# A change to a kernel

A Trainium2 kernel in raw Bass for eight cores. Each change is traced through the code before it is run; then its result is given, and at the end why.

## The inputs

From the reference program:

~~~python
kernel_name = 'mk_conv_seq_d1_conv_nchw256_8d740e'
_drawn_inputs = setup_inputs
def setup_inputs(seed: int = 0):
    np.random.seed(seed)
    _w = jnp.asarray
    def _rec_inputs():
        import jax
        import jax.numpy as jnp
        _gk = jax.random.key(seed)
        x = -0.0002091 + 1 * jax.random.normal(jax.random.fold_in(_gk, 1), (32, 256, 56, 56), jnp.float32)
        return x
    x = _rec_inputs()
    def _L0_conv_setup():
        import jax, jax.numpy as jnp
        import numpy as np
        B, C, H, W = (32, 256, 56, 56)
        WS = 7
        NH = 4
        DH = 64
        CMID = 256
        EPS = 1e-05
        def _depthwise(x, w):
            return jax.lax.conv_general_dilated(x, w, window_strides=(1, 1), padding='SAME', feature_group_count=x.shape[1], dimension_numbers=('NCHW', 'OIHW', 'NCHW'))
        key = jax.random.key(seed)
        ks = jax.random.split(key, 12)
        return {'x': jax.random.normal(ks[0], (B, C, H, W), jnp.float32), 'bn_gamma': jnp.ones((C,), jnp.float32), 'bn_beta': jnp.zeros((C,), jnp.float32), 'bn_mean': jnp.zeros((C,), jnp.float32), 'bn_var': jnp.ones((C,), jnp.float32), 'w_qk': jax.random.normal(ks[1], (2 * C, C), jnp.float32) * 0.05, 'w_v': jax.random.normal(ks[2], (CMID, C), jnp.float32) * 0.05, 'w_conv3': jax.random.normal(ks[3], (CMID, 1, 3, 3), jnp.float32) * 0.1, 'w_conv5': jax.random.normal(ks[4], (CMID, 1, 5, 5), jnp.float32) * 0.1, 'w_conv7': jax.random.normal(ks[5], (CMID, 1, 7, 7), jnp.float32) * 0.1, 'attn_w': jax.random.uniform(ks[6], (1, CMID, 1, 1), jnp.float32), 'c3_w': jax.random.uniform(ks[7], (1, CMID, 1, 1), jnp.float32), 'c5_w': jax.random.uniform(ks[8], (1, CMID, 1, 1), jnp.float32), 'c7_w': jax.random.uniform(ks[9], (1, CMID, 1, 1), jnp.float32), 'w_proj': jax.random.normal(ks[10], (C, CMID), jnp.float32) * 0.05}
    _L0_conv_all = _L0_conv_setup()
    _L0_conv_in = {k: v for k, v in _L0_conv_all.items() if k in ('bn_gamma', 'bn_beta', 'bn_mean', 'bn_var', 'w_qk', 'w_v', 'w_conv3', 'w_conv5', 'w_conv7', 'attn_w', 'c3_w', 'c5_w', 'c7_w', 'w_proj', )}
    del _L0_conv_all
    return {
        "x": x,
        "L0_conv_bn_gamma": _L0_conv_in["bn_gamma"],
        "L0_conv_bn_beta": _L0_conv_in["bn_beta"],
        "L0_conv_bn_mean": _L0_conv_in["bn_mean"],
        "L0_conv_bn_var": _L0_conv_in["bn_var"],
        "L0_conv_w_qk": _L0_conv_in["w_qk"],
        "L0_conv_w_v": _L0_conv_in["w_v"],
        "L0_conv_w_conv3": _L0_conv_in["w_conv3"],
        "L0_conv_w_conv5": _L0_conv_in["w_conv5"],
        "L0_conv_w_conv7": _L0_conv_in["w_conv7"],
        "L0_conv_attn_w": _L0_conv_in["attn_w"],
        "L0_conv_c3_w": _L0_conv_in["c3_w"],
        "L0_conv_c5_w": _L0_conv_in["c5_w"],
        "L0_conv_c7_w": _L0_conv_in["c7_w"],
        "L0_conv_w_proj": _L0_conv_in["w_proj"],
    }
def setup_inputs(seed=0):
    import zlib
    import numpy as np
    out = dict(_drawn_inputs(seed))
    spreads = {'L0_conv_bn_gamma': (1.0, 0.2),
     'L0_conv_bn_beta': (0.0, 0.1),
     'L0_conv_bn_mean': (0.0, 0.1),
     'L0_conv_bn_var': (1.0, 0.2)}
    factors = {}
    for name, (base, spread) in spreads.items():
        noise = np.random.default_rng([zlib.crc32(name.encode()), seed]).standard_normal(out[name].shape)
        drawn = base * np.exp(spread * noise) if base else spread * noise
        out[name] = jnp.asarray(drawn.astype(out[name].dtype))
    for name, factor in factors.items():
        out[name] = (out[name] * factor).astype(out[name].dtype)
    return out
~~~

## The kernel

This version passes the check below. Parts that the changes do not touch are left out, as marked.

~~~python
from contextlib import ExitStack
import concourse.bass as bass
from concourse import mybir
ALU = mybir.AluOpType
ACT = mybir.ActivationFunctionType
F32 = mybir.dt.float32
F16 = mybir.dt.float16
AX_X = mybir.AxisListType.X
NCORES = 8
P = 128
WS = 7
T = WS * WS
DH = 64
EPS = 1e-5
def window_attention_block(nc, x, w_qk_t, w_v_t, w_proj_t, bn, taps_in, out):
    B, C, HW = x.shape
    H = W = 56
    N1, N2 = H // WS, W // WS
    KC = C // P
    ROW = N2 * T
    PAD = ROW + DH - T
    PAIRS = N2 // 2
    CP = P
    T2 = 2 * T
    BANK = 512
    WB = BANK // P
    NW = N1 * N2
    CB = BANK // NW
    CSTEPS = CP // (2 * CB)
    YW = 4
    SCALE = float(DH) ** -0.5
    G2 = 13
    UP = 64.0
    UP_OUT = 8.0
    PASSES = ((0, 0), (0, 1), (1, 0))
    NP = len(PASSES)
    QUARTERS = ((0, 0), (1, 1), (0, 1), (1, 0))
    TAP_GROUPS = -(-T // WB)
    WARM_UP = 28
    ctx = ExitStack()
    with ctx:
        def sb(name, shape, dt=F32):
            return ctx.enter_context(nc.sbuf_tensor(name, shape, dt))
        def sem(name):
            return ctx.enter_context(nc.semaphore(name))
        ps = ctx.enter_context(nc.psum_tensor("ps", [P, 8, BANK], F32))
        QKB, VB, SB, OB = 0, 2, 4, 6
        QK_ORDER = (2, 3, 0, 1)
        CONVB, CONVB_LAST = (QKB, SB, QKB, SB, OB, QKB, OB, SB), (QKB, SB, VB, QKB, SB, VB, OB, SB)
        CTB = (OB, QKB)
        def conv_banks(i):
            return CONVB if i + 1 < B else CONVB_LAST
        xb = sb("xb", [P, 2, KC, HW])
        xf = sb("xf", [P, 2, KC, ROW])
        xn = sb("xn", [P, 2, 2, KC, N2, DH], F16)
        q = sb("q", [P, 2, KC, PAD], F16)
        k = sb("k", [P, 2, KC, ROW], F16)
        kd_flat = sb("kd", [P, 2 * KC * 2 * ROW], F16)
        vc = sb("vc", [P, NW * CP])
        O = sb("O", [P, 2, N1, ROW])
        taps = sb("taps", [P, 2 * CP * T2 + P - T2], F16)
        Pn = sb("Pn", [P, PAIRS, KC, 2, T])
        ph = sb("ph", [P, 2, 2, PAIRS // 2, KC, 2, DH], F16)
        pt = sb("pt", [P, 2, 2 * PAIRS * KC // 2, P], F16)
        xc_flat = sb("xc", [P, 2 * 2 * 2 * ROW], F16)
        mx = sb("mx", [P, 2, N2])
        sm = sb("sm", [P, 2, N2])
        rs = sb("rs", [P, 2, N2])
        wqk = sb("wqk", [P, 2, KC, 2 * C], F16)
        wv = sb("wv", [P, 2, KC, 2, CP], F16)
        wp = sb("wp", [P, 2, 2, C], F16)
        ident = sb("ident", [P, P])
        zero = sb("zero", [P, 1])
        bnp = sb("bnp", [P, 4, KC])
        bna = sb("bna", [P, 5, KC])
        consts = sb("consts", [P, 2, KC])
        aw = sb("aw", [P, 2])
        ones = sb("ones", [P, 1])
        warm = sb("warm", [P, 1])
        kd = kd_flat[:].rearrange("p (e u o w t) -> p u o e w t", u=2, o=KC, e=2, t=T)
        kd_rows = kd_flat[:].rearrange("p (e u o t) -> p e u o t", u=2, o=KC, e=2)
        xc = xc_flat[:].rearrange("p (u r e t) -> p u r e t", u=2, r=2, e=2)
        NS, NF = WS * G2 * WS, 2 * C
        shift = xc_flat[0:T, 0:NS].rearrange("p (c a b) -> p c a b", a=G2, b=WS)
        weff_flat = xc_flat[0:T, NS:NS + NF].rearrange("p (u c) -> p u c", u=2)
        weff = xc_flat[0:T, NS:NS + NF].rearrange("p (u o e d) -> p u o e d", u=2, o=KC, e=2)
        stage, used = O[:].rearrange("p e r t -> p (e r t)"), [0]
        def staged(n, parts=P):
            used[0] += n
            return stage[0:parts, used[0] - n:used[0]]
        NQ, NV = KC * 2 * C, KC * 2 * CP
        w_in = staged(NQ + NV + 2 * C)
        NK = KC * (T + 25 + 9 + 3) + 2
# ... lines 94 to 105 left out
        pads_zero = sem("pads_zero")
# ... lines 107 to 128 left out
        x_second = sem("x_second_rows_loaded")
        x_loaded = sem("x_loaded")
        stored = sem("stored")
        xf_ready = sem("xf_ready")
        xn_hi = sem("xn_hi")
        xn_lo = sem("xn_lo")
        qk_done = sem("qk_done")
        qk_hi = sem("qk_hi")
        qk_lo = sem("qk_lo")
        k_spread = sem("k_spread")
        v_done = sem("v_done")
        v_hi = sem("v_hi")
        v_lo = sem("v_lo")
        s_done = sem("s_done")
        max_ready = sem("max_ready")
        s_read = sem("s_read")
        exp_ready = sem("exp_ready")
        sum_ready = sem("sum_ready")
        rec_ready = sem("rec_ready")
        p_ready = sem("p_ready")
        p_hi = sem("p_hi")
        p_lo = sem("p_lo")
        p_turned = sem("p_turned")
        pv_done = sem("pv_done")
        o_read = sem("o_read")
        conv_done = sem("conv_done")
# ... lines 155 to 162 left out
        res_done = sem("res_done")
        R1, R2, R4 = N1, 2 * N1, 4 * N1
        C2 = 2 * CSTEPS
        XC_POOL = 5
        XC_VECTOR = N1 - XC_POOL
        def xc_pool(i):
            return XC_POOL if i + 1 < B else 0
        x_v = x.rearrange("b (k p) n -> b p k n", p=P)
        out_v = out.rearrange("b (k p) n -> b p k n", p=P)
        def rows_of(t, lo, hi, a=slice(0, WS)):
            return t.rearrange("p (a i w) -> p a i w", a=WS, i=N1)[:, a, lo:hi]
        EARLY, LATE = 2 * KC, KC
        def pixels(t, r):
            v = t.rearrange("p (a i b j) -> p i j a b", a=WS, i=N1, b=WS, j=N2)
            return v[:, r]
        def tokens(t):
            return t.rearrange("p (j t) -> p j t", t=T)
        Pw = Pn[:, :, :, :, 0:T].rearrange("p (b r) o e k -> p b (r o e) k", b=2)
        S = ps[:, SB:SB + 2, 0:ROW].rearrange("p b (g k) -> p b g k", k=T)
        vq = vc[:].bitcast(F16).rearrange("p (u x c y) -> p u x c y", u=2, x=NW // YW, y=YW)
        conv = vc[0:T2].rearrange("p (h x c y) -> p h x c y", h=2, x=NW // YW, y=YW // 2)
        tap_cols = taps[:, 0:2 * CP * T2].rearrange("p (u c k) -> p u c k", u=2, c=CP)
        taps_f32 = taps[:].bitcast(F32)
        TAP_WORDS = (2 * CP * T2 + P - T2) // 2
        DVE_CLEARS, ACT_CLEARS = TAP_WORDS // 8, 2 * (TAP_WORDS // 8)
        CLEAR = TAP_WORDS // 16
        def qk_parts(u, g):
            src = ps[:, (QKB, QKB + 1, VB, VB + 1)[g], 0:ROW]
            h = QK_ORDER[g]
            return (q[:, u, h, 0:ROW] if h < KC else k[:, u, h - KC]), src
        def wqk_half(half, u):
            n = slice((1 - half) * C, (2 - half) * C)
            return wqk[:, u, :, n], w_in[:, 0:NQ].rearrange("p (k n) -> p k n", k=KC)[:, :, n]
        def window(n):
            return divmod(n, YW)
        def v_parts(u, r, b):
            x0 = (r % N1 * N2 + b * WB) // YW
            bank = (VB if r == N1 else QKB) + b
            return [(vq[:, u, x0 + x],
                     ps[:, bank, x * YW * CP:(x + 1) * YW * CP].rearrange("p (y c) -> p c y", y=YW))
                    for x in range(WB // YW)]
        def v_head(u, n, ob):
            x, y = window(n)
            return vq[:, u, x, ob * DH:(ob + 1) * DH, y]
        def p_split(u, b):
            return ph[:, b, u, :, :, :, 0:T].rearrange("p r o e k -> p (r o e) k")
        def conv_part(i, s, b):
            cps = slice((2 * s + b) * CB, (2 * s + b + 1) * CB)
            return conv[:, :, :, cps], ps[0:T2, conv_banks(i)[s] + b].rearrange("p (n h x y) -> p h x n y", n=CB, h=2, y=YW // 2)
        def tap_part(g, u, e):
            n = min(WB, T - g * WB)
            return (tap_cols[DH * e:DH * e + T, u, :, T * e + g * WB:T * e + g * WB + n],
                    ps[DH * e:DH * e + T, SB + u, 0:n * P].rearrange("p (k c) -> p c k", k=n))
        TAPS_BY_ROW = (0, 0, 2, 4, 6, 8, 10, 12, TAP_GROUPS)
        SCORES_BY_ROW = (0, 8, 12)
        SHIFT_ROWS, SUM_ROWS = (2, 3), (5, 6)
        CONV_BEFORE, CONV_BEFORE_LAST = 2, 3
        LOAD_ROWS, STORE_ROWS = range(2, 2 + EARLY), range(2 + EARLY, 2 + EARLY + KC)
        HALF = N1 // 2
        STORES = 2 * KC
        TAPS_IN_ROW = [range(*TAPS_BY_ROW[r:r + 2]) for r in range(N1)]
        block = ctx.enter_context(nc.Block())
        @block.sync
        def _(sp):
            def load(n, kc, lo, hi, a=slice(0, WS)):
                sp.dma_start(rows_of(xb[:, n % 2, kc], lo, hi, a),
                             rows_of(x_v[n][:, kc], lo, hi, a)).then_inc(x_loaded, 16)
            def store(n, kc, lo, hi):
                sp.dma_start(rows_of(out_v[n][:, kc], lo, hi), rows_of(xb[:, n % 2, kc], lo, hi)).then_inc(stored, 16)
            sp.dma_start(bnp[:], bn).then_inc(bn_loaded, 16)
            for kc in range(KC):
                sp.dma_start(rows_of(xb[:, 0, kc], 0, 1), rows_of(x_v[0][:, kc], 0, 1)).then_inc(x_first, 16)
            sp.dma_start(w_in[:, 0:NQ], w_qk_t).then_inc(wqk_loaded, 16)
            sp.dma_start(k_in, taps_in).then_inc(loads, 16)
            sp.dma_start(w_in[:, NQ:NQ + NV], w_v_t).then_inc(wv_loaded, 16)
            for kc in range(KC):
                sp.dma_start(rows_of(xb[:, 0, kc], 1, 4), rows_of(x_v[0][:, kc], 1, 4)).then_inc(x_second, 16)
            def spread_k(i, r):
                sp.wait_ge(qk_lo, i * R4 + 4 * r + KC)
                for e in range(2):
                    p = slice(DH * e, DH * (e + 1))
                    sp.dma_start(kd_rows[p, e], k[p]).then_inc(k_spread, 16)
            def turn_p(i, r):
                for b in range(2):
                    sp.wait_ge(p_lo, i * R2 + 2 * r + b + 1)
                    if r or i:
                        sp.wait_ge(pv_done, i * R1 + r)
                    sp.dma_start_transpose(pt[:, b], ph[:, b].rearrange("p u r o e k -> p (u r o e k)")).then_inc(
                        p_turned, 16)
            spread_k(0, 0)
            sp.dma_start(w_in[:, NQ + NV:], w_proj_t).then_inc(wp_loaded, 16)
            for kc in range(KC):
                sp.dma_start(rows_of(xb[:, 0, kc], 4, N1), rows_of(x_v[0][:, kc], 4, N1)).then_inc(x_loaded, 16)
            for i in range(B):
                for r in range(1, N1 + 1):
                    if i + 1 < B and r in LOAD_ROWS:
                        sp.wait_ge(s_done, i * R2 + 2 * r)
                        if i and r == LOAD_ROWS[0]:
                            sp.wait_ge(stored, (i * STORES - KC) * 16)
                        kc, part = divmod(r - LOAD_ROWS[0], 2)
                        load(i + 1, kc, 0, HALF, (slice(0, WS // 2), slice(WS // 2, WS))[part])
                    elif i and r in STORE_ROWS:
                        sp.wait_ge(s_done, i * R2 + 2 * r)
                        store(i - 1, r - STORE_ROWS[0], HALF, N1)
                    if r < N1 or i + 1 < B:
                        spread_k(i, r)
                    if i == 0 or r > 1:
                        turn_p(i, r - 1)
                if i + 1 < B:
                    if i:
                        sp.wait_ge(stored, i * STORES * 16)
                    for kc in range(KC):
                        load(i + 1, kc, HALF, N1)
                    sp.wait_ge(res_done, (i + 1) * R2 + 2 * HALF)
                    for kc in range(KC):
                        store(i, kc, 0, HALF)
                    turn_p(i, N1)
            last, cuts = B - 1, (0, 5, N1)
            for lo, hi in zip(cuts, cuts[1:]):
                for kc in range(KC):
                    sp.wait_ge(res_done, B * R2 + 2 * (hi - 1) + kc + 1)
                    sp.dma_start(rows_of(out_v[last][:, kc], lo, hi),
                                 rows_of(xb[:, last % 2, kc], lo, hi)).then_inc(stored, 16)
            sp.wait_ge(stored, (last * STORES + KC * (len(cuts) - 1)) * 16)
        @block.gpsimd
        def _(pool):
            nc.gpsimd.memset(zero[:], 0.0).then_inc(pads_zero, 1)
            nc.gpsimd.memset(ident[:], 0.0).then_inc(pool_chain, 1)
            nc.gpsimd.memset(ones[:], 1.0).then_inc(pool_chain, 1)
            nc.gpsimd.memset(shift_f32, 0.0).then_inc(pool_chain, 1)
            pool.wait_ge(pool_chain, 3)
            nc.gpsimd.affine_select(out=ident[:], in_=ident[:], compare_op=ALU.not_equal, fill=1.0, base=0,
                                    pattern=[[-1, P]], channel_multiplier=1).then_inc(ident_ready, 1)
            nc.gpsimd.memset(xn[:].rearrange("p u b k j t -> p (u b k j) t")[:, :, T:], 0.0).then_inc(pads_zero, 1)
            nc.gpsimd.memset(q[:].rearrange("p u o t -> p (u o) t")[:, :, ROW:], 0.0).then_inc(pads_zero, 1)
            nc.gpsimd.memset(kd_flat[:].bitcast(F32), 0.0).then_inc(pads_zero, 1)
            nc.gpsimd.memset(ph[:].rearrange("p b u r o e k -> p (b u r o e) k")[:, :, T:], 0.0).then_inc(pads_zero, 1)
            R = WS // 2
            for b_out in range(WS):
                lo, hi = max(0, b_out - R), min(WS, b_out + R + 1)
                mid = shift_f32[:, b_out, R:R + WS, lo:hi]
                m = nc.gpsimd.affine_select(out=mid, in_=mid, compare_op=ALU.not_equal, fill=1.0,
                                            base=-(lo - b_out + R), pattern=[[-WS, WS], [-1, hi - lo]],
                                            channel_multiplier=1)
            m.then_inc(shift_drawn, 1)
            def merge_taps():
                steps = [3]
                pool.wait_ge(loads, 16)
                def then(ins):
                    steps[0] += 1
                    ins.then_inc(pool_chain, 1)
                    pool.wait_ge(pool_chain, steps[0])
                def weight(w, n):
                    flat = w.rearrange("p o a b -> p o (a b)")
                    then(nc.gpsimd.tensor_tensor(flat, flat, cw[:, n].unsqueeze(2).broadcast_to(list(flat.shape)),
                                                 ALU.mult))
                weight(w7, 0)
# ... lines 320 to 325 left out
                one = w7[:, :, WS // 2, WS // 2]
                nc.gpsimd.tensor_tensor(one, one, ones[:].broadcast_to([P, KC]), ALU.add).then_inc(weff_ready, 1)
            def clear_taps(lo, hi):
                for at in range(lo, hi, CLEAR):
                    m = nc.gpsimd.memset(taps_f32[:, at:min(at + CLEAR, hi)], 0.0)
                m.then_inc(taps_zero, 1)
# ... lines 332 to 336 left out
            def split_xn(i, r):
                if r >= 2:
                    pool.wait_ge(v_done, i * R2 + 2 * (r - 1))
                    pool.wait_ge(qk_done, i * R4 + 4 * (r - 1))
                pool.wait_ge(xf_ready, KC * (i * R1 + r + 1))
                whole = xf[:, r % 2].rearrange("p k (j t) -> p k j t", t=T)
                high, low = (xn[:, u, r % 2, :, :, 0:T] for u in range(2))
                nc.gpsimd.tensor_tensor(high, whole, ones[:].unsqueeze(2).unsqueeze(3).broadcast_to([P, KC, N2, T]),
                                        ALU.mult).then_inc(xn_hi, 1)
                pool.wait_ge(xn_hi, i * R1 + r)
                nc.gpsimd.tensor_tensor(low, whole, high, ALU.subtract).then_inc(xn_lo, 1)
            def normalise_p(i, r):
                for b in range(2):
                    pool.wait_ge(rec_ready, i * R2 + 2 * r + b + 1)
                    nc.gpsimd.tensor_tensor(Pw[:, b], Pw[:, b], rs[:, b].unsqueeze(2).broadcast_to([P, N2, T]),
                                            ALU.mult).then_inc(p_ready, 1)
            def p_low(i, r):
                for b in range(2):
                    pool.wait_ge(p_hi, i * R2 + 2 * r + b + 1)
                    nc.gpsimd.tensor_tensor(p_split(1, b), Pw[:, b], p_split(0, b), ALU.subtract).then_inc(p_lo, 1)
            def xc_low(i, r):
                for b in range(2 if r < xc_pool(i) else 1):
                    t = slice(b * WB * T, (b + 1) * WB * T)
                    pool.wait_ge(xc_hi, i * R2 + 2 * r + b + 1)
                    nc.gpsimd.tensor_tensor(xc[:, 1, r % 2, :, t], O[:, :, r, t], xc[:, 0, r % 2, :, t],
                                            ALU.subtract).then_inc(xc_lo, 1)
# ... lines 363 to 380 left out
        def _(pe):
            def transpose_weff():
                pe.wait_ge(weff_ready, 1)
                for ob in range(KC):
                    m = nc.tensor.transpose(ps[0:T, SB, ob * P:(ob + 1) * P],
                                            w7[:, ob].rearrange("p a b -> p (a b)"), ident[:])
                m.then_inc(weff_t_done, 1)
            def build_taps(r, g):
                pe.wait_ge(shift_ready, 1)
                pe.wait_ge(weff_lo, 1)
                if g:
                    pe.wait_ge(taps_hi, g)
                    pe.wait_ge(taps_lo, g)
                pe.wait_ge(s_read, 2 * r)
                for k in range(g * WB, min(g * WB + WB, T)):
                    a, b = k // WS, k % WS
# ... lines 397 to 403 left out
            def project_qk(i, r, groups):
                pe.wait_ge(xn_lo, i * R1 + r + 1)
                for g in groups:
                    if r and g < 2:
                        pe.wait_ge(v_lo, i * R2 + 2 * (r - 1) + g + 1)
                    elif r == 1:
                        pe.wait_ge(res_done, (i + 1) * R2)
                    if r and g >= 2:
                        pe.wait_ge(qk_lo, i * R4 + 4 * (r - 1) + g + 1)
                    h = QK_ORDER[g]
                    for n, (u, v) in enumerate(PASSES):
                        for kc in range(KC):
                            m = nc.tensor.matmul(tokens(qk_parts(0, g)[1]), wqk[:, u, kc, h * P:(h + 1) * P],
                                                 xn[:, v, r % 2, kc, :, 0:T], start=(n == 0 and kc == 0),
                                                 stop=(n == NP - 1 and kc == KC - 1))
                    m.then_inc(qk_done, 1)
            def project_v(i, r, b):
                pe.wait_ge(xn_lo, i * R1 + r + 1)
                pe.wait_ge(qk_lo, i * R4 + 4 * r + b + 1 + (KC if r == N1 else 0))
                bank = (VB if r == N1 else QKB) + b
                for j in range(b * WB, (b + 1) * WB):
                    for n, (u, v) in enumerate(PASSES):
                        for kc in range(KC):
                            for e in range(2):
                                m = nc.tensor.matmul(ps[DH * e:DH * (e + 1), bank, j % WB * CP:(j % WB + 1) * CP],
                                                     xn[:, u, r % 2, kc, j], wv[:, v, kc, e],
                                                     start=(n == 0 and kc == 0), stop=(n == NP - 1 and kc == KC - 1))
                m.then_inc(v_done, 1)
            def scores_start(i, r):
                pe.wait_ge(qk_lo, i * R4 + 4 * (r + 1))
                pe.wait_ge(k_spread, (i * R1 + r + 1) * 2 * 16)
                if i == 0 and r == 0:
                    pe.wait_ge(weff_lo, 1)
                if i == 0 and r < N1:
                    pe.wait_ge(taps_hi, TAPS_BY_ROW[r + 1])
                    pe.wait_ge(taps_lo, TAPS_BY_ROW[r + 1])
            def scores(i, r, g):
                p, ob, w = g // 4, g // 2 % 2, g % 2
                t = (2 * p + w) * T
                b, s = p // 2, (p % 2 * KC + ob) * T2
                if r and g % N2 == 0:
                    pe.wait_ge(s_read, i * R2 + 2 * (r - 1) + b + 1)
                for n, (u, v) in enumerate(PASSES):
                    m = nc.tensor.matmul(tokens(ps[DH * w:DH * (w + 1), SB + b, s:s + T2]), q[:, u, ob, t:t + DH],
                                         kd[:, v, ob, :, 2 * p + w], start=(n == 0), stop=(n == NP - 1))
                if g % N2 == N2 - 1:
                    m.then_inc(s_done, 1)
            def all_scores(i, r):
                scores_start(i, r)
                for g in range(2 * N2):
                    scores(i, r, g)
            def attend(i, r):
                pe.wait_ge(p_turned, (i * R1 + r + 1) * 2 * 16)
                pe.wait_ge(v_lo, i * R2 + 2 * (r + 1))
                if r:
                    pe.wait_ge(o_read, i * R2 + 2 * r)
                for j in range(N2):
                    for n, (u, v) in enumerate(PASSES):
                        for e, ob in QUARTERS:
                            rows = slice(DH * e, DH * (e + 1))
                            g, at = j // 2 % 2 * KC + ob, j % 2 * DH
                            m = nc.tensor.matmul(ps[DH * ob:DH * (ob + 1), OB + e, j * T:(j + 1) * T],
                                                 v_head(u, r * N2 + j, ob)[rows],
                                                 pt[rows, j // WB, v * PAIRS * KC // 2 + g, at:at + T],
                                                 start=(n == 0), stop=(n == NP - 1))
                m.then_inc(pv_done, 1)
            def convolve_bank(i, s, b):
                banks = conv_banks(i)
                first = banks[s]
                if s == 0 and b == 0:
                    pe.wait_ge(v_lo, (i + 1) * R2)
                before = max((n for n in range(s) if banks[n] == first), default=None)
                if before is not None:
                    pe.wait_ge((conv_read, conv_read_b)[b], i * CSTEPS + before + 1)
                elif first == SB:
                    pe.wait_ge(s_read, (i + 1) * R2)
                elif first in (QKB, VB) and i + 1 < B:
                    pe.wait_ge(qk_lo, (i + 1) * R4 + 4 * (first == VB) + 2 * (first == QKB))
                elif first == OB:
                    pe.wait_ge(o_read, (i + 1) * R2)
                for n8 in range(CB):
                    cp = (2 * s + b) * CB + n8
                    for n, (u, v) in enumerate(PASSES):
                        at = (u * CP + cp) * T2
                        to = ps[:, first + b, n8 * NW:(n8 + 1) * NW].rearrange("p (h x y) -> p x h y", h=2, y=YW // 2)
                        m = nc.tensor.matmul(to, taps[:, at:at + P],
                                             vq[:, v, :, cp].rearrange("p x (h y) -> p x h y", h=2), start=(n == 0), stop=(n == NP - 1))
                m.then_inc(conv_done, 1)
            def convolve(i, steps):
                for s in steps:
                    for b in range(2):
                        convolve_bank(i, s, b)
            def transpose_conv(i, r):
                if r == 0:
                    pe.wait_ge(conv_read, (i + 1) * CSTEPS)
                    pe.wait_ge(conv_read_b, (i + 1) * CSTEPS)
                for j in range(N2):
                    if r >= 2 and j % WB == 0:
                        pe.wait_ge(xcs_ready, i * R2 + 2 * (r - 2) + j // WB + 1)
                    x, y = window(r * N2 + j)
                    m = nc.tensor.transpose(ps[:, CTB[r % 2] + j // WB, j % WB * T2:(j % WB + 1) * T2],
                                            conv[:, y // 2, x, :, y % 2], ident[0:T2, 0:T2])
                    if j % WB == WB - 1:
                        m.then_inc(ct_done, 1)
            def project_out(i, r):
                by_vector = max(r + 1 - xc_pool(i), 0)
                pe.wait_ge(xc_lo, i * (R2 - XC_VECTOR) + 2 * (r + 1) - by_vector)
                if by_vector:
                    pe.wait_ge(xc_lo_b, i * XC_VECTOR + by_vector)
                if i == 0 and r == 0:
                    pe.wait_ge(weights_lo, 2)
                for ob in range(KC):
                    if r:
                        pe.wait_ge(res_done, (i + 1) * R2 + 2 * (r - 1) + ob + 1)
                    elif i + 1 < B:
                        pe.wait_ge(v_lo, (i + 1) * R2 + ob + 1)
                    for n, (u, v) in enumerate(PASSES):
                        for e in range(2):
                            m = nc.tensor.matmul(ps[:, VB + ob, 0:ROW], wp[:, u, e, ob * P:(ob + 1) * P],
                                                 xc[:, v, r % 2, e], start=(n == 0 and e == 0),
                                                 stop=(n == NP - 1 and e == 1))
                    m.then_inc(proj_done, 1)
            pe.wait_ge(ident_ready, 1)
            pe.wait_ge(bn_ready, 1)
            for _ in range(WARM_UP):
                nc.tensor.transpose(ps[:, OB, 0:P], ident[:], ident[:])
            pe.wait_ge(pads_zero, 5)
            for half in range(2):
                pe.wait_ge(wqk_lo, half + 1)
                project_qk(0, 0, (2 * half, 2 * half + 1))
            transpose_weff()
            pe.wait_ge(weights_lo, 1)
            for b in range(2):
                project_v(0, 0, b)
            all_scores(0, 0)
            for i in range(B):
                ahead = i + 1 < B
                for r in range(1, N1 + 1):
                    taps_here = TAPS_IN_ROW[r] if i == 0 and r < N1 else ()
                    before = 0 if r < N1 else CONV_BEFORE if ahead else CONV_BEFORE_LAST
                    if r < N1 or ahead:
                        project_qk(i, r, (0, 1))
                    if r >= 2:
# ... lines 547 to 566 left out
                convolve(i, range(before, CSTEPS))
                transpose_conv(i, 0)
                transpose_conv(i, 1)
                if ahead:
                    scores_start(i, N1)
                for r in range(N1):
                    if r + 2 < N1:
                        transpose_conv(i, r + 2)
                    if ahead:
                        for g in range(*(SCORES_BY_ROW + (2 * N2,) * N1)[r:r + 2]):
                            scores(i, N1, g)
                    project_out(i, r)
        @block.scalar
        def _(act):
            act.wait_ge(var_ready, 1)
            nc.scalar.activation(bna[:, 1], bna[:, 0], ACT.Sqrt).then_inc(root_ready, 1)
            act.wait_ge(pads_zero, 1)
            nc.scalar.activation(warm[:], zero[:], ACT.Exp)
            nc.scalar.copy(taps_f32[:, DVE_CLEARS:DVE_CLEARS + ACT_CLEARS],
                           zero[:].broadcast_to([P, ACT_CLEARS])).then_inc(taps_zero, 1)
            act.wait_ge(bn_ready, 1)
            def normalise(i, r, halves=range(KC)):
                image = i + r // N1
                if image == 0 and r == 0:
                    act.wait_ge(x_first, 16 * KC)
                elif image == 0 and r == 1:
                    act.wait_ge(x_second, 16 * KC)
                elif image == 0 and r == 4:
                    act.wait_ge(x_loaded, 16 * KC)
                elif r == N1:
                    act.wait_ge(x_loaded, (image * (EARLY + LATE)) * 16)
                elif image and r == HALF:
                    act.wait_ge(x_loaded, (KC + image * (EARLY + LATE)) * 16)
                if r >= 2:
                    act.wait_ge(xn_lo, i * R1 + r - 1)
                for kc in halves:
                    nc.scalar.activation(
                        xf[:, r % 2, kc].rearrange("p (j a b) -> p j a b", a=WS, b=WS),
                        pixels(xb[:, image % 2, kc], r % N1), ACT.Identity,
                        bias=bna[:, 3, kc:kc + 1], scale=bna[:, 2, kc:kc + 1]).then_inc(xf_ready, 1)
            def qk_high(i, r, groups):
                if r and 0 in groups:
                    act.wait_ge(s_done, i * R2 + 2 * r)
                for g in groups:
                    act.wait_ge(qk_done, i * R4 + 4 * r + g + 1)
                    nc.scalar.mul(*qk_parts(0, g), 1.0 / UP).then_inc(qk_hi, 1)
            def v_high(i, r, banks=range(2)):
                for b in banks:
                    if r == N1 and b == 0:
                        act.wait_ge(ct_done, i * R2 + 2)
                    act.wait_ge(v_done, i * R2 + 2 * r + b + 1)
                    for dst, src in v_parts(0, r, b):
                        m = nc.scalar.mul(dst, src, 1.0 / UP)
                    m.then_inc(v_hi, 1)
            def exponentials(i, r, halves=range(2)):
                for b in halves:
                    act.wait_ge(s_read, i * R2 + 2 * r + b + 1)
                    nc.scalar.activation(Pw[:, b], Pw[:, b], ACT.Exp, scale=SCALE).then_inc(exp_ready, 1)
            def p_high(i, r):
                for b in range(2):
                    act.wait_ge(p_ready, i * R2 + 2 * r + b + 1)
                    if r or i:
                        act.wait_ge(p_turned, (i * R1 + r) * 2 * 16)
                    nc.scalar.copy(p_split(0, b), Pw[:, b]).then_inc(p_hi, 1)
            def read_o(i, r):
                act.wait_ge(pv_done, i * R1 + r + 1)
                for e in range(2):
                    nc.scalar.mul(O[:, e, r], ps[:, OB + e, 0:ROW], aw[:, e:e + 1]).then_inc(o_read, 1)
            def read_conv(i, s):
                if s == 0:
                    act.wait_ge(pv_done, (i + 1) * R1)
                act.wait_ge(conv_done, i * C2 + 2 * s + 1)
                nc.scalar.mul(*conv_part(i, s, 0), 1.0 / (UP * UP_OUT)).then_inc(conv_read, 1)
            def xc_high(i, r):
                if r >= 2:
                    act.wait_ge(proj_done, i * R2 + 2 * (r - 1))
                for b in range(2):
                    act.wait_ge(xcs_ready, i * R2 + 2 * r + b + 1)
                    t = slice(b * WB * T, (b + 1) * WB * T)
                    nc.scalar.copy(xc[:, 0, r % 2, :, t], O[:, :, r, t]).then_inc(xc_hi, 1)
            def read_taps(g):
                act.wait_ge(taps_done, g + 1)
                for e in range(2):
                    m = nc.scalar.copy(*tap_part(g, 0, e))
                m.then_inc(taps_hi, 1)
            normalise(0, 0)
            act.wait_ge(wqk_loaded, 16)
            for half in range(2):
                nc.scalar.mul(*wqk_half(half, 0), UP).then_inc(wqk_hi, 1)
            act.wait_ge(wv_loaded, 16)
            nc.scalar.mul(wv[:, 0].rearrange("p k e n -> p (k e n)"), w_in[:, NQ:NQ + NV], UP).then_inc(weights_hi, 1)
            act.wait_ge(shift_drawn, 1)
            nc.scalar.copy(shift, shift_f32).then_inc(shift_ready, 1)
            act.wait_ge(pads_zero, 5)
            qk_high(0, 0, (0, 1))
            normalise(0, 1)
            qk_high(0, 0, (2, 3))
            act.wait_ge(weff_t_done, 1)
            nc.scalar.mul(weff_flat[:, 0], ps[0:T, SB, 0:C], UP).then_inc(weff_hi, 1)
            act.wait_ge(loads, 16)
            nc.scalar.mul(aw[:], aw_in, 1.0 / UP_OUT).then_inc(aw_ready, 1)
            v_high(0, 0)
            normalise(0, 2)
            for i in range(B):
                ahead = i + 1 < B
                for r in range(1, N1 + 1):
                    taps_here = TAPS_IN_ROW[r] if i == 0 and r < N1 else ()
                    if i == 0 or r > 1:
                        exponentials(i, r - 1)
                    if r < N1 or ahead:
                        qk_high(i, r, (0, 1))
                    if i == 0 and r == 1:
# ... lines 679 to 719 left out
        def _(dve):
            steps = [0]
            def then(ins):
                steps[0] += 1
                ins.then_inc(chain, 1)
                dve.wait_ge(chain, steps[0])
# ... lines 726 to 741 left out
            def low(dst, whole, scale, high):
                return nc.vector.scalar_tensor_tensor(out=dst, in0=whole, scalar=scale, in1=high, op0=ALU.mult,
                                                      op1=ALU.subtract)
            def weights_low(n):
                w, cols, up = ((wv, slice(NQ, NQ + NV), UP), (wp, slice(NQ + NV, NQ + NV + 2 * C), UP_OUT))[n]
                dve.wait_ge(weights_hi, n + 1)
                names = "abc"[:len(w.shape) - 2]
                flat = f"p {' '.join(names)} -> p ({' '.join(names)})"
                low(w[:, 1].rearrange(flat), w_in[:, cols], up, w[:, 0].rearrange(flat)).then_inc(weights_lo, 1)
# ... lines 751 to 764 left out
            def qk_low(i, r, groups):
                for g in groups:
                    dve.wait_ge(qk_hi, i * R4 + 4 * r + g + 1)
                    low(*qk_parts(1, g), 1.0 / UP, qk_parts(0, g)[0]).then_inc(qk_lo, 1)
            def v_low(i, r, banks=range(2)):
                for b in banks:
                    dve.wait_ge(v_hi, i * R2 + 2 * r + b + 1)
                    for (dst, src), (high, _) in zip(v_parts(1, r, b), v_parts(0, r, b)):
                        m = low(dst, src, 1.0 / UP, high)
                    m.then_inc(v_lo, 1)
            def softmax_shift(i, r, halves=range(2)):
                for b in halves:
                    n = i * R2 + 2 * r + b + 1
                    dve.wait_ge(s_done, n)
                    nc.vector.tensor_reduce(mx[:, b], S[:, b], AX_X, ALU.max).then_inc(max_ready, 1)
                    dve.wait_ge(max_ready, n)
                    if r or i:
                        dve.wait_ge(p_lo, n - 2)
                    nc.vector.tensor_tensor(Pw[:, b], S[:, b], mx[:, b].unsqueeze(2).broadcast_to([P, N2, T]),
                                            ALU.subtract).then_inc(s_read, 1)
            def softmax_sum(i, r, halves=range(2)):
                for b in halves:
                    n = i * R2 + 2 * r + b + 1
                    dve.wait_ge(exp_ready, n)
                    nc.vector.tensor_reduce(sm[:, b], Pw[:, b], AX_X, ALU.add).then_inc(sum_ready, 1)
                    dve.wait_ge(sum_ready, n)
                    nc.vector.reciprocal(rs[:, b], sm[:, b]).then_inc(rec_ready, 1)
            def read_conv(i, s):
                if s == 0:
                    dve.wait_ge(pv_done, (i + 1) * R1)
                dve.wait_ge(conv_done, i * C2 + 2 * s + 2)
                dst, src = conv_part(i, s, 1)
                nc.vector.tensor_scalar(dst, src, 1.0 / (UP * UP_OUT), None, ALU.mult).then_inc(conv_read_b, 1)
            def combine(i, r):
                if r == 0:
                    dve.wait_ge(o_read, (i + 1) * R2)
                for b in range(2):
                    dve.wait_ge(ct_done, i * R2 + 2 * r + b + 1)
                    t = slice(b * WB * T, (b + 1) * WB * T)
                    o = O[:, :, r, t].rearrange("p e (j q) -> p e j q", q=T)
                    nc.vector.tensor_tensor(
                        o, ps[:, CTB[r % 2] + b, 0:WB * T2].rearrange("p (j e q) -> p e j q", j=WB, e=2), o,
                        ALU.add).then_inc(xcs_ready, 1)
            def xc_low(i, r):
                t = slice(WB * T, 2 * WB * T)
                dve.wait_ge(xc_hi, i * R2 + 2 * r + 2)
                nc.vector.tensor_tensor(xc[:, 1, r % 2, :, t], O[:, :, r, t], xc[:, 0, r % 2, :, t],
                                        ALU.subtract).then_inc(xc_lo_b, 1)
            def residual(i, r):
                for ob in range(KC):
                    dve.wait_ge(proj_done, i * R2 + 2 * r + ob + 1)
                    px = pixels(xb[:, i % 2, ob], r)
                    nc.vector.tensor_tensor(px, ps[:, VB + ob, 0:ROW].rearrange("p (j a b) -> p j a b", a=WS, b=WS),
                                            px, ALU.add).then_inc(res_done, 1)
            def read_taps(g):
                dve.wait_ge(taps_done, g + 1)
                for e in range(2):
                    m = nc.vector.tensor_copy(*tap_part(g, 1, e))
                m.then_inc(taps_lo, 1)
# ... lines 824 to 826 left out
            dve.wait_ge(weff_hi, 1)
            low(weff_flat[:, 1], ps[0:T, SB, 0:C], UP, weff_flat[:, 0]).then_inc(weff_lo, 1)
            v_low(0, 0)
            softmax_shift(0, 0)
# ... lines 831 to 871 left out
def kernel(x, L0_conv_bn_gamma, L0_conv_bn_beta, L0_conv_bn_mean, L0_conv_bn_var, L0_conv_w_qk, L0_conv_w_v,
# ... lines 873 to 878 left out
    B, C, H, W = x.shape
    KC = C // P
    BC = B // NCORES
    def halves(a):
        a = np.asarray(a)
        return np.ascontiguousarray(np.moveaxis(a.reshape(KC, P, *a.shape[1:]), 0, 1))
# ... lines 885 to 900 left out
    args = [nc.dram_tensor(f"in_{n}", a.shape, mybir.dt.from_np(a.dtype), kind="ExternalInput").ap()
            for n, a in arrays.items()]
    out = nc.dram_tensor("out_x", (BC, C, H * W), F32, kind="ExternalOutput").ap()
# ... lines 904 to 909 left out
~~~

## The check

Each version is built for the chip and then run in the instruction-level simulator with its race detector on. The run must end, and the outputs must be finite and agree with the reference within bounds. A version can fail by a data race, a semaphore race, a deadlock, NaN or inf, wrong values, a read of memory that it has not written, or a refusal by the build. The simulator fills memory that was never written with NaN and refuses most reads of bytes that still belong to an earlier tile.

## Change 1, to the kernel above

~~~diff
--- before.py
+++ after.py
@@ -55,13 +55,12 @@
         xn = sb("xn", [P, 2, 2, KC, N2, DH], F16)
         q = sb("q", [P, 2, KC, PAD], F16)
         k = sb("k", [P, 2, KC, ROW], F16)
-        kd_flat = sb("kd", [P, 2 * KC * 2 * ROW], F16)
         vc = sb("vc", [P, NW * CP])
         O = sb("O", [P, 2, N1, ROW])
         taps = sb("taps", [P, 2 * CP * T2 + P - T2], F16)
         Pn = sb("Pn", [P, PAIRS, KC, 2, T])
-        ph = sb("ph", [P, 2, 2, PAIRS // 2, KC, 2, DH], F16)
-        pt = sb("pt", [P, 2, 2 * PAIRS * KC // 2, P], F16)
+        ph = sb("ph", [P, 2, PAIRS, KC, 2, DH], F16)
+        pt = sb("pt", [P, 2, PAIRS * KC, P], F16)
         xc_flat = sb("xc", [P, 2 * 2 * 2 * ROW], F16)
         mx = sb("mx", [P, 2, N2])
         sm = sb("sm", [P, 2, N2])
@@ -77,8 +76,6 @@
         aw = sb("aw", [P, 2])
         ones = sb("ones", [P, 1])
         warm = sb("warm", [P, 1])
-        kd = kd_flat[:].rearrange("p (e u o w t) -> p u o e w t", u=2, o=KC, e=2, t=T)
-        kd_rows = kd_flat[:].rearrange("p (e u o t) -> p e u o t", u=2, o=KC, e=2)
         xc = xc_flat[:].rearrange("p (u r e t) -> p u r e t", u=2, r=2, e=2)
         NS, NF = WS * G2 * WS, 2 * C
         shift = xc_flat[0:T, 0:NS].rearrange("p (c a b) -> p c a b", a=G2, b=WS)
@@ -135,7 +132,6 @@
         qk_done = sem("qk_done")
         qk_hi = sem("qk_hi")
         qk_lo = sem("qk_lo")
-        k_spread = sem("k_spread")
         v_done = sem("v_done")
         v_hi = sem("v_hi")
         v_lo = sem("v_lo")
@@ -177,7 +173,7 @@
             return v[:, r]
         def tokens(t):
             return t.rearrange("p (j t) -> p j t", t=T)
-        Pw = Pn[:, :, :, :, 0:T].rearrange("p (b r) o e k -> p b (r o e) k", b=2)
+        Pw = Pn[:].rearrange("p r o e k -> p e (r o) k")
         S = ps[:, SB:SB + 2, 0:ROW].rearrange("p b (g k) -> p b g k", k=T)
         vq = vc[:].bitcast(F16).rearrange("p (u x c y) -> p u x c y", u=2, x=NW // YW, y=YW)
         conv = vc[0:T2].rearrange("p (h x c y) -> p h x c y", h=2, x=NW // YW, y=YW // 2)
@@ -205,7 +201,7 @@
             x, y = window(n)
             return vq[:, u, x, ob * DH:(ob + 1) * DH, y]
         def p_split(u, b):
-            return ph[:, b, u, :, :, :, 0:T].rearrange("p r o e k -> p (r o e) k")
+            return ph[:, u, :, :, b, 0:T].rearrange("p r o k -> p (r o) k")
         def conv_part(i, s, b):
             cps = slice((2 * s + b) * CB, (2 * s + b + 1) * CB)
             return conv[:, :, :, cps], ps[0:T2, conv_banks(i)[s] + b].rearrange("p (n h x y) -> p h x n y", n=CB, h=2, y=YW // 2)
@@ -214,7 +210,7 @@
             return (tap_cols[DH * e:DH * e + T, u, :, T * e + g * WB:T * e + g * WB + n],
                     ps[DH * e:DH * e + T, SB + u, 0:n * P].rearrange("p (k c) -> p c k", k=n))
         TAPS_BY_ROW = (0, 0, 2, 4, 6, 8, 10, 12, TAP_GROUPS)
-        SCORES_BY_ROW = (0, 8, 12)
+        SCORES_BY_ROW = (0, 4, 6)
         SHIFT_ROWS, SUM_ROWS = (2, 3), (5, 6)
         CONV_BEFORE, CONV_BEFORE_LAST = 2, 3
         LOAD_ROWS, STORE_ROWS = range(2, 2 + EARLY), range(2 + EARLY, 2 + EARLY + KC)
@@ -237,19 +233,13 @@
             sp.dma_start(w_in[:, NQ:NQ + NV], w_v_t).then_inc(wv_loaded, 16)
             for kc in range(KC):
                 sp.dma_start(rows_of(xb[:, 0, kc], 1, 4), rows_of(x_v[0][:, kc], 1, 4)).then_inc(x_second, 16)
-            def spread_k(i, r):
-                sp.wait_ge(qk_lo, i * R4 + 4 * r + KC)
-                for e in range(2):
-                    p = slice(DH * e, DH * (e + 1))
-                    sp.dma_start(kd_rows[p, e], k[p]).then_inc(k_spread, 16)
             def turn_p(i, r):
-                for b in range(2):
-                    sp.wait_ge(p_lo, i * R2 + 2 * r + b + 1)
-                    if r or i:
-                        sp.wait_ge(pv_done, i * R1 + r)
-                    sp.dma_start_transpose(pt[:, b], ph[:, b].rearrange("p u r o e k -> p (u r o e k)")).then_inc(
+                if r or i:
+                    sp.wait_ge(pv_done, i * R1 + r)
+                for u, split in enumerate((p_hi, p_lo)):
+                    sp.wait_ge(split, i * R2 + 2 * (r + 1))
+                    sp.dma_start_transpose(pt[:, u], ph[:, u].rearrange("p r o e k -> p (r o e k)")).then_inc(
                         p_turned, 16)
-            spread_k(0, 0)
             sp.dma_start(w_in[:, NQ + NV:], w_proj_t).then_inc(wp_loaded, 16)
             for kc in range(KC):
                 sp.dma_start(rows_of(xb[:, 0, kc], 4, N1), rows_of(x_v[0][:, kc], 4, N1)).then_inc(x_loaded, 16)
@@ -264,8 +254,6 @@
                     elif i and r in STORE_ROWS:
                         sp.wait_ge(s_done, i * R2 + 2 * r)
                         store(i - 1, r - STORE_ROWS[0], HALF, N1)
-                    if r < N1 or i + 1 < B:
-                        spread_k(i, r)
                     if i == 0 or r > 1:
                         turn_p(i, r - 1)
                 if i + 1 < B:
@@ -295,8 +283,7 @@
                                     pattern=[[-1, P]], channel_multiplier=1).then_inc(ident_ready, 1)
             nc.gpsimd.memset(xn[:].rearrange("p u b k j t -> p (u b k j) t")[:, :, T:], 0.0).then_inc(pads_zero, 1)
             nc.gpsimd.memset(q[:].rearrange("p u o t -> p (u o) t")[:, :, ROW:], 0.0).then_inc(pads_zero, 1)
-            nc.gpsimd.memset(kd_flat[:].bitcast(F32), 0.0).then_inc(pads_zero, 1)
-            nc.gpsimd.memset(ph[:].rearrange("p b u r o e k -> p (b u r o e) k")[:, :, T:], 0.0).then_inc(pads_zero, 1)
+            nc.gpsimd.memset(ph[:].rearrange("p u r o e k -> p (u r o e) k")[:, :, T:], 0.0).then_inc(pads_zero, 1)
             R = WS // 2
             for b_out in range(WS):
                 lo, hi = max(0, b_out - R), min(WS, b_out + R + 1)
@@ -431,26 +418,26 @@
                 m.then_inc(v_done, 1)
             def scores_start(i, r):
                 pe.wait_ge(qk_lo, i * R4 + 4 * (r + 1))
-                pe.wait_ge(k_spread, (i * R1 + r + 1) * 2 * 16)
                 if i == 0 and r == 0:
                     pe.wait_ge(weff_lo, 1)
                 if i == 0 and r < N1:
                     pe.wait_ge(taps_hi, TAPS_BY_ROW[r + 1])
                     pe.wait_ge(taps_lo, TAPS_BY_ROW[r + 1])
             def scores(i, r, g):
-                p, ob, w = g // 4, g // 2 % 2, g % 2
-                t = (2 * p + w) * T
-                b, s = p // 2, (p % 2 * KC + ob) * T2
-                if r and g % N2 == 0:
-                    pe.wait_ge(s_read, i * R2 + 2 * (r - 1) + b + 1)
+                p, ob = divmod(g, KC)
+                if r and g == 0:
+                    pe.wait_ge(s_read, i * R2 + 2 * r)
                 for n, (u, v) in enumerate(PASSES):
-                    m = nc.tensor.matmul(tokens(ps[DH * w:DH * (w + 1), SB + b, s:s + T2]), q[:, u, ob, t:t + DH],
-                                         kd[:, v, ob, :, 2 * p + w], start=(n == 0), stop=(n == NP - 1))
-                if g % N2 == N2 - 1:
-                    m.then_inc(s_done, 1)
+                    for e, w in QUARTERS:
+                        rows, t = slice(DH * e, DH * (e + 1)), (2 * p + w) * T
+                        m = nc.tensor.matmul(ps[DH * w:DH * (w + 1), SB + e, g * T:(g + 1) * T],
+                                             q[rows, u, ob, t:t + DH], k[rows, v, ob, t:t + T],
+                                             start=(n == 0), stop=(n == NP - 1))
+                        if g == PAIRS * KC - 1 and n == NP - 1 and w != e:
+                            m.then_inc(s_done, 1)
             def all_scores(i, r):
                 scores_start(i, r)
-                for g in range(2 * N2):
+                for g in range(PAIRS * KC):
                     scores(i, r, g)
             def attend(i, r):
                 pe.wait_ge(p_turned, (i * R1 + r + 1) * 2 * 16)
@@ -461,10 +448,10 @@
                     for n, (u, v) in enumerate(PASSES):
                         for e, ob in QUARTERS:
                             rows = slice(DH * e, DH * (e + 1))
-                            g, at = j // 2 % 2 * KC + ob, j % 2 * DH
+                            g, at = j // 2 * KC + ob, j % 2 * DH
                             m = nc.tensor.matmul(ps[DH * ob:DH * (ob + 1), OB + e, j * T:(j + 1) * T],
                                                  v_head(u, r * N2 + j, ob)[rows],
-                                                 pt[rows, j // WB, v * PAIRS * KC // 2 + g, at:at + T],
+                                                 pt[rows, v, g, at:at + T],
                                                  start=(n == 0), stop=(n == NP - 1))
                 m.then_inc(pv_done, 1)
             def convolve_bank(i, s, b):
@@ -527,7 +514,7 @@
             pe.wait_ge(bn_ready, 1)
             for _ in range(WARM_UP):
                 nc.tensor.transpose(ps[:, OB, 0:P], ident[:], ident[:])
-            pe.wait_ge(pads_zero, 5)
+            pe.wait_ge(pads_zero, 4)
             for half in range(2):
                 pe.wait_ge(wqk_lo, half + 1)
                 project_qk(0, 0, (2 * half, 2 * half + 1))
@@ -573,7 +560,7 @@
                     if r + 2 < N1:
                         transpose_conv(i, r + 2)
                     if ahead:
-                        for g in range(*(SCORES_BY_ROW + (2 * N2,) * N1)[r:r + 2]):
+                        for g in range(*(SCORES_BY_ROW + (PAIRS * KC,) * N1)[r:r + 2]):
                             scores(i, N1, g)
                     project_out(i, r)
         @block.scalar
@@ -657,7 +644,7 @@
             nc.scalar.mul(wv[:, 0].rearrange("p k e n -> p (k e n)"), w_in[:, NQ:NQ + NV], UP).then_inc(weights_hi, 1)
             act.wait_ge(shift_drawn, 1)
             nc.scalar.copy(shift, shift_f32).then_inc(shift_ready, 1)
-            act.wait_ge(pads_zero, 5)
+            act.wait_ge(pads_zero, 4)
             qk_high(0, 0, (0, 1))
             normalise(0, 1)
             qk_high(0, 0, (2, 3))
~~~

### Trace

1. Hunks in order.
- Buffers: `kd_flat` goes. `ph` becomes [P, 2(u), 4, 2, 2, 64] and `pt` becomes [P, 2(u), 8, 128].
- Views `kd` and `kd_rows`, and semaphore `k_spread`, go.
- `Pw` now splits Pn by e; `p_split` picks e=b.
- `SCORES_BY_ROW` is (0, 4, 6).
- SP: `spread_k` goes. `turn_p` transposes per u, with waits on `p_hi` and `p_lo`.
- Pool: the kd memset goes, and the ph pad view changes.
- PE: `scores` becomes four 64-row quarters into bank SB+e. The `s_done` increments move, `attend` indexes `pt[rows, v, g]`, and `pads_zero` is 4.
- PE tail loop bound is PAIRS*KC. ACT waits `pads_zero` 4.

2. Sizes. Old ph holds 2·2·2·2·2·64 = 2048 halves and the new one 2·4·2·2·64 = 2048. Old pt is 2·8·128 and new pt is 2·8·128. The removed kd is 3136·2 = 6272 bytes, a multiple of 32, so later 32-byte alignment is not shifted. Space only shrinks.

3. Operands of `scores`. PAIRS=4, KC=2, so g runs 0..7. Columns g*T..(g+1)*T reach 392, inside a bank of 512. q reads t:t+64. The largest t is 7·49=343, reaching 407 = PAD, and columns 392..406 are the zeroed pad. k reads to 392 = ROW. Both operands use partitions 64e..64e+63, and the output starts at 64w. Those starts are 0 or 64, legal tile positions. Both operands are F16 in SBUF.

4. Does any pair of row tiles write one PSUM bank? The bank is SB+e and the row tile is e, so e=0 and e=1 always go to different banks. The two w values are separate quadrants of a bank. The Trainium skill's PSUM page forbids different row tiles in one bank at once; the `SB + e` index avoids that.

5. Accumulation flags. For g=0, n=0 opens four groups, at (bank 0,w 0), (bank 1,w 1), (bank 0,w 1), (bank 1,w 0), all distinct bank × quadrant pairs. n=1 and n=2 add there. g=1 then clears bits in the same zero regions, but g=0 is finished and its data stays. For g=7 the same holds, so no open group loses its bits.

6. `s_done`. At g=7, n=2 the quarters come as (0,0), (1,1), (0,1), (1,0). Increments sit on (0,1), the last write of bank SB, and on (1,0), the last write of SB+1. The TensorE page of the Trainium skill states that MATMULs complete in program order. DVE's wait for `i*R2+2*r+1` then reads bank SB while the PE may write only SB+1. The even count covers all quarters. Two increments per row is the same total as before.

7. Reuse of S. For r=1 the g=0 wait is `s_read` ≥ i*R2+2, both banks of row 0; for r=8 it is i*R2+16. The conv's use of SB is closed by `transpose_conv(i, 0)` waiting for `conv_read` and `conv_read_b` at (i+1)*8, which comes before scores(i, N1). CTB banks are OB and QKB. At image 0 row 0, `weff_lo` protects `transpose_weff`'s SB bytes.

8. k is now read by the PE itself. Who writes before? ACT high and DVE low; `scores_start` waits `qk_lo` ≥ i*R4+4*(r+1), all four groups. Who overwrites? `QK_ORDER` puts k in groups 0 and 1. `qk_high` with 0 in groups waits `s_done` ≥ i*R2+2*r, every score matmul of the prior row, and `qk_low` follows `qk_hi`. For row N1 it waits i*R2+16. The removed `k_spread` wait protected only kd.

9. Meaning of the layout. Bank e, column group g=(pair, ob) and partition (w, query) give channel half e. `Pw` as "p e (r o) k" has r stride 196 = 2·98, so r and o merge to 8 steps of 98. `Pw[:, b]` is [P, 8, 49], equal to `S[:, b]`, `mx[:, b]` and `rs[:, b]` broadcasts. Output rows 49..63 are products of the next window's q or the zero pad, finite.

10. Transpose. `ph[:, u]` has 1024 columns; column (r o e k) falls in block g = r*2+o at row 64e+k. `attend` for j=5, ob=1 reads g = 2·2+1 = 5, at 64, rows 64e, split v. That is pair 2, w=1, head half e: right. j=0 gives g=0, at 0; j=7, ob=1 gives g=7, at 64. u=0 is high and v=0 is high in PASSES, consistent. Key rows 49..63 are the zeroed pads, and the new memset view covers all 32 groups.

11. `turn_p` order. u=0 waits `p_hi` ≥ i*R2+2*(r+1), both halves; u=1 waits `p_lo` likewise. Overwriting pt is held by `pv_done` ≥ i*R1+r once, before both DMAs. `attend` waits the full (i*R1+r+1)*32. Is ph high overwritten early? `p_high` waits `p_turned` ≥ (i*R1+r)*32, all DMAs of earlier rows; Pool's low write follows this row's `p_hi`. Both transposes are on SP, one stream.

12. Pw reuse: `softmax_shift` waits `p_lo` ≥ n-2, same half of the previous row. Halves interleave by 49 words but share no byte.

13. `pads_zero`: zero, xn, q, ph make 4, matching the PE and ACT waits. SP reads ph only after `p_hi`, which follows ACT's wait for 4. Any wait in unprinted DVE lines is not visible.

14. Tail schedule. Before, half 0 of the next row finished at PE r=0 and half 1 at r=2. Now r=0 does g 0..3, r=1 does 4,5, r=2 does 6,7, so both increments come at r=2. `SHIFT_ROWS` is (2, 3). Does DVE's half-0 shift block something the PE needs first? The PE needs `transpose_conv(i, 4)`, waiting for combine row 2, and `project_out(i, 1)`, waiting for residual row 0 and xc row 1. If the shift at row 2 follows combine 2, no cycle forms. The DVE body is left out, so this stays the one open risk.

15. SP's cycle check: loads in row r wait `s_done` i*R2+2*r, reached by scores of row r-1, which no longer need SP's spread. `turn_p(i, r-1)` follows, and `qk_high` does not wait on it. SP thus has fewer dependencies than before.

16. Weighing. No printed race, layout error or count mismatch remains. The riskiest new access is the PE's direct read of k, closed by `act.wait_ge(s_done, i * R2 + 2 * r)` and `pe.wait_ge(qk_lo, ...)`. The leading residual possibility is a tail deadlock around `SHIFT_ROWS`, which no printed line shows. The forecast is a pass.

Verdict before the run: it passes the check (chance of passing: 83 in 100).

### Result

The version failed with a semaphore race.

~~~text
SemaphoreRace: Activation (I-14153) waits for semaphore $129 x_loaded >= 32, which can be met by SP (I-61) (incremented it to 16), SP (I-62) (incremented it to 32) and also by SP (I-62) (incremented it to 32), SP (I-68) (incremented it to 48): on hardware the wait may pass after either.
~~~

## Trying a fix

The message says that `normalise(0, 4)` on Activation waits for `x_loaded` >= 32, meant for SP I-61 and I-62, the loads of rows 4 to `N1`. I-68, the first `load(1, ...)` at `r == 2`, adds 16 that the wait does not count. SP issues it after `s_done` >= 4, which does not depend on that Activation wait. Before change 1, row 1's scores also needed `k_spread` >= 64, from copies queued on SP behind I-61 and I-62. Their strongly ordered increments followed those loads. Removing the `k_spread` wait cut that link. The repair must order each image's first early load after all earlier `x_loaded` increments. SP's own wait does so; the counted total is `KC + i * (EARLY + LATE)` DMAs. Images 1 and 2 repeat the pattern, with only the `stored` wait between, so the wait covers them too.

~~~diff
--- before.py
+++ after.py
@@ -248,4 +248,6 @@
                     if i + 1 < B and r in LOAD_ROWS:
                         sp.wait_ge(s_done, i * R2 + 2 * r)
+                        if r == LOAD_ROWS[0]:
+                            sp.wait_ge(x_loaded, (KC + i * (EARLY + LATE)) * 16)
                         if i and r == LOAD_ROWS[0]:
                             sp.wait_ge(stored, (i * STORES - KC) * 16)
~~~

SP waits for 32, 128 and 224, exactly what it has issued on `x_loaded` by then, so I-68 and its later counterparts follow every counted increment. The waited DMAs depend on nothing issued later, so no new cycle forms. The waits for 96, 192 and 288 stay separated from the late loads by `turn_p`. What remains is a second fault hidden so far: the tail order around `SHIFT_ROWS` in the left-out Vector lines. A pass is more likely. Chance of passing: 79 in 100.

The patched version passed the check.

The run confirms that one SP wait removes the race and that the tail schedule runs; the patched version was not run on a chip. It cures the fault, and gives up issuing the next image's first early load while counted loads are in flight. Three wordings need correcting. "The repair must order each image's first early load after all earlier `x_loaded` increments" is too strict: ordering that load after the Activation wait would also do. "copies queued on SP behind I-61 and I-62": `spread_k(0, 0)` was issued before them, so half of the 64 came from there. "with only the `stored` wait between": `res_done`, `turn_p` and `s_done` waits stand there too. The `stored` waits for 32 and 96 count every store issued by then, the last two of them behind the late loads on SP's queue, so they already give a link of the same kind as the old one, and no run shows the new wait needed for images 1 and 2.

## Why change 1 failed

An increment that a wait does not count is safe when ordered after the wait or after the increments that it counts. The old link rested on queue order and, by the Trainium skill's DMA page, on strongly ordered increments, since shapes of 128 and 64 partitions use all 16 engines. A chip can be harmed: engines finish independently, so one engine's later increment can stand in for another's missing one and ACT could read unloaded `xb` rows.

The trace in hindsight. Step 8 went wrong: "The removed `k_spread` wait protected only kd." It considered only the bytes of `kd` and `k`, not what the wait told SP through `s_done`. Step 15 then counted it as harmless that "SP thus has fewer dependencies than before", and checked loads only for a cycle. No step examined `x_loaded`. Step 16's "No printed race, layout error or count mismatch remains" was therefore false as well.

The printed code was enough to raise the question: two loads bring `x_loaded` to 32, ACT waits for at least 32 at r=4, and `load(n, kc, ...)` adds to it again from r=2. After the diff, the printed part of the chain to `s_done` ≥ 4 has no wait on any DMA issued after those two loads.

Step 14's tail concern about `SHIFT_ROWS` was the wrong residual risk; the patched version keeps that schedule and passes. The recounts in steps 2, 7, 9 and 13 hold.

To carry over. When a change deletes a DMA and its completion wait, list each earlier DMA on that queue whose completion the wait implied. Then check, for every wait on a shared DMA semaphore, that each increment it does not count is still ordered after that wait or after the increments that it counts.
